# A change to a kernel

A Trainium2 kernel in Tile for eight cores. Each change is traced through the code before it is run; then its result is given, and at the end why.

## The reference

~~~python
import numpy as np
import jax
import jax.numpy as jnp
def _softmax(x, axis=-1):
    return jax.nn.softmax(x, axis=axis)
def _gelu(x):
    return jax.nn.gelu(x, approximate=True)
def _silu(x):
    return jax.nn.silu(x)
def _sigmoid(x):
    return jax.nn.sigmoid(x)
def _layernorm(x, axis=-1, eps=1e-05):
    m = jnp.mean(x, axis=axis, keepdims=True)
    v = jnp.var(x, axis=axis, keepdims=True)
    return (x - m) / jnp.sqrt(v + eps)
def _scatter_add(tgt, idx, src, axis=0):
    return tgt.at[idx].add(src)
def _segment_sum(src, seg, n):
    return jax.ops.segment_sum(src, seg, n)
kernel_name = 'mk_seq_preln_d1_jaxref_r8_8ba3ef'
def setup_float32(seed: int=0):
    np.random.seed(seed)
    _w = jnp.asarray
    def _L0_attn_setup():
        import jax, jax.numpy as jnp
        import numpy as np
        B, S, IN_DIM, D_MODEL, NUM_HEADS = (4, 256, 128, 128, 16)
        HEAD_DIM = D_MODEL // NUM_HEADS
        CAUSAL = True
        NEG = -9000000000000000.0
        def _xavier(key, shape):
            fan_out, fan_in = shape
            limit = (6.0 / (fan_in + fan_out)) ** 0.5
            return jax.random.uniform(key, shape, jnp.float32, -limit, limit)
        key = jax.random.key(0)
        ks = jax.random.split(key, 5)
        x = jax.random.normal(ks[0], (B, S, IN_DIM), jnp.float32)
        Wq = _xavier(ks[1], (D_MODEL, IN_DIM))
        Wk = _xavier(ks[2], (D_MODEL, IN_DIM))
        Wv = _xavier(ks[3], (D_MODEL, IN_DIM))
        Wo = _xavier(ks[4], (D_MODEL, D_MODEL))
        bq = jnp.zeros((D_MODEL,), jnp.float32)
        bk = jnp.zeros((D_MODEL,), jnp.float32)
        bv = jnp.zeros((D_MODEL,), jnp.float32)
        bo = jnp.zeros((D_MODEL,), jnp.float32)
        return {'x': x, 'Wq': Wq, 'bq': bq, 'Wk': Wk, 'bk': bk, 'Wv': Wv, 'bv': bv, 'Wo': Wo, 'bo': bo}
    _L0_attn_in = _L0_attn_setup()
    def _L0_ffn_setup():
        import jax, jax.numpy as jnp
        import numpy as np
        D_MODEL, FF_DIM = (128, 256)
        N_SHARED, N_ROUTED, TOP_K = (1, 8, 2)
        BATCH, SEQ = (2, 256)
        key = jax.random.key(0)
        ks = jax.random.split(key, 8)
        init = lambda k, shape: jax.random.normal(k, shape, jnp.float32) * 0.02
        x = jax.random.normal(ks[0], (BATCH, SEQ, D_MODEL), jnp.float32)
        Wg = init(ks[1], (D_MODEL, N_ROUTED))
        Ws1 = init(ks[2], (D_MODEL, FF_DIM))
        Ws3 = init(ks[3], (D_MODEL, FF_DIM))
        Ws2 = init(ks[4], (FF_DIM, D_MODEL))
        We1 = init(ks[5], (N_ROUTED, D_MODEL, FF_DIM))
        We3 = init(ks[6], (N_ROUTED, D_MODEL, FF_DIM))
        We2 = init(ks[7], (N_ROUTED, FF_DIM, D_MODEL))
        return {'x': x, 'Wg': Wg, 'Ws1': Ws1, 'Ws3': Ws3, 'Ws2': Ws2, 'We1': We1, 'We3': We3, 'We2': We2}
    _L0_ffn_in = _L0_ffn_setup()
    _d = {'L0_attn_x': _L0_attn_in['x'], 'L0_attn_Wq': _L0_attn_in['Wq'], 'L0_attn_bq': _L0_attn_in['bq'], 'L0_attn_Wk': _L0_attn_in['Wk'], 'L0_attn_bk': _L0_attn_in['bk'], 'L0_attn_Wv': _L0_attn_in['Wv'], 'L0_attn_bv': _L0_attn_in['bv'], 'L0_attn_Wo': _L0_attn_in['Wo'], 'L0_attn_bo': _L0_attn_in['bo'], 'L0_ffn_Wg': _L0_ffn_in['Wg'], 'L0_ffn_Ws1': _L0_ffn_in['Ws1'], 'L0_ffn_Ws3': _L0_ffn_in['Ws3'], 'L0_ffn_Ws2': _L0_ffn_in['Ws2'], 'L0_ffn_We1': _L0_ffn_in['We1'], 'L0_ffn_We3': _L0_ffn_in['We3'], 'L0_ffn_We2': _L0_ffn_in['We2']}
    _x0 = _d['L0_attn_x']
    _d['L0_attn_x'] = jax.random.normal(jax.random.fold_in(jax.random.key(0), 1), (4, 1024, 128), dtype=_x0.dtype)
    del _x0
    return _d
def reference_float32(L0_attn_x, L0_attn_Wq, L0_attn_bq, L0_attn_Wk, L0_attn_bk, L0_attn_Wv, L0_attn_bv, L0_attn_Wo, L0_attn_bo, L0_ffn_Wg, L0_ffn_Ws1, L0_ffn_Ws3, L0_ffn_Ws2, L0_ffn_We1, L0_ffn_We3, L0_ffn_We2):
    def _L0_attn_ref(x, Wq, bq, Wk, bk, Wv, bv, Wo, bo):
        import jax, jax.numpy as jnp
        import numpy as np
        B, S, IN_DIM, D_MODEL, NUM_HEADS = (4, 256, 128, 128, 16)
        HEAD_DIM = D_MODEL // NUM_HEADS
        CAUSAL = True
        NEG = -9000000000000000.0
        def _xavier(key, shape):
            fan_out, fan_in = shape
            limit = (6.0 / (fan_in + fan_out)) ** 0.5
            return jax.random.uniform(key, shape, jnp.float32, -limit, limit)
        batch, seq, _ = x.shape
        q = x @ Wq.T + bq
        k = x @ Wk.T + bk
        v = x @ Wv.T + bv
        def split(t):
            return t.reshape(batch, seq, NUM_HEADS, HEAD_DIM).transpose(0, 2, 1, 3)
        q, k, v = (split(q), split(k), split(v))
        scores = jnp.einsum('bhqd,bhkd->bhqk', q, k) / jnp.sqrt(jnp.float32(HEAD_DIM))
        if CAUSAL:
            mask = jnp.tril(jnp.ones((seq, seq), bool))
            scores = jnp.where(mask, scores, jnp.float32(NEG))
        attn = jax.nn.softmax(scores, axis=-1)
        out = jnp.einsum('bhqk,bhkd->bhqd', attn, v)
        out = out.transpose(0, 2, 1, 3).reshape(batch, seq, D_MODEL)
        return out @ Wo.T + bo
    def _L0_ffn_ref(x, Wg, Ws1, Ws3, Ws2, We1, We3, We2):
        import jax, jax.numpy as jnp
        import numpy as np
        D_MODEL, FF_DIM = (128, 256)
        N_SHARED, N_ROUTED, TOP_K = (1, 8, 2)
        BATCH, SEQ = (2, 256)
        B, S, d = x.shape
        E = Wg.shape[1]
        xf = x.reshape(-1, d)
        T = xf.shape[0]
        gates = jax.nn.sigmoid(xf @ Wg)
        vals, idx = jax.lax.top_k(gates, TOP_K)
        vals = vals / vals.sum(axis=-1, keepdims=True)
        w = jnp.zeros((T, E), x.dtype).at[jnp.arange(T)[:, None], idx].add(vals)
        shared = jax.nn.silu(xf @ Ws1) * (xf @ Ws3) @ Ws2
        h = jax.nn.silu(jnp.einsum('td,edf->tef', xf, We1)) * jnp.einsum('td,edf->tef', xf, We3)
        routed = jnp.einsum('tef,efd,te->td', h, We2, w)
        out = (shared + routed) / (N_SHARED + TOP_K)
        return out.reshape(B, S, d)
    x = L0_attn_x
    x = x + _L0_attn_ref(_layernorm(x, axis=-1), L0_attn_Wq, L0_attn_bq, L0_attn_Wk, L0_attn_bk, L0_attn_Wv, L0_attn_bv, L0_attn_Wo, L0_attn_bo)
    x = x + _L0_ffn_ref(_layernorm(x, axis=-1), L0_ffn_Wg, L0_ffn_Ws1, L0_ffn_Ws3, L0_ffn_Ws2, L0_ffn_We1, L0_ffn_We3, L0_ffn_We2)
    return x
_drawn_inputs = setup_float32
def setup_float32(seed=0):
    import zlib
    import numpy as np
    out = dict(_drawn_inputs(seed))
    spreads = {'L0_attn_bq': (0.0, 0.664),
     'L0_attn_bk': (0.0, 0.8),
     'L0_attn_bv': (0.0, 0.1),
     'L0_attn_bo': (0.0, 0.1)}
    factors = {'L0_ffn_Wg': 8.0,
     'L0_ffn_Ws1': 8.0,
     'L0_ffn_Ws3': 8.0,
     'L0_ffn_Ws2': 8.0,
     'L0_ffn_We1': 8.0,
     'L0_ffn_We3': 8.0,
     'L0_ffn_We2': 8.0}
    for name, (base, spread) in spreads.items():
        noise = np.random.default_rng([zlib.crc32(name.encode()), seed]).standard_normal(out[name].shape)
        drawn = base * np.exp(spread * noise) if base else spread * noise
        out[name] = jnp.asarray(drawn.astype(out[name].dtype))
    for name, factor in factors.items():
        out[name] = (out[name] * factor).astype(out[name].dtype)
    return out
def setup_inputs():
    return {k: jnp.asarray(v).astype(jnp.bfloat16) for k, v in setup_float32(0).items()}
def reference(**inputs):
    out = reference_float32(**{k: v.astype(jnp.float32) for k, v in inputs.items()})
    return jax.tree.map(lambda v: v.astype(jnp.bfloat16), out)
~~~

## The kernel

This version passes the check below.

~~~python
from contextlib import ExitStack
import ml_dtypes
import numpy as np
from concourse import bass, mybir
BF = mybir.dt.bfloat16
FH = mybir.dt.float16
F32 = mybir.dt.float32
ACT = mybir.ActivationFunctionType
ALU = mybir.AluOpType
ENG = mybir.EngineType
EPS = 1e-5
H, NS = 16, 4
MASKED = -60000.0
SCALE = 1.0 / float(np.sqrt(8.0))
def input_shard_spec():
    return {"L0_attn_x": (("core_a", "core_b"), None, None)}
def kernel(tc, ins, outs):
    nc = tc.nc
    out = outs[0]
    x = ins["L0_attn_x"]
    par = nc.gpsimd.partition_id() & 1
    par_pe = {}
    k = np.arange(128)[:, None]
    i = np.arange(64)[None, :]
    masks = np.stack([np.where(k <= 2 * i + p, 0.0, MASKED) for p in range(2)], 0).astype(np.float16)
    mask_d = nc.inline_tensor(masks, name="causal_masks")
    hm = np.zeros((128, H, 128), np.float16)
    for h in range(H):
        hm[8 * h : 8 * h + 8, h, :] = 1.0
    hm_d = nc.inline_tensor(hm, name="head_masks")
    eyes = np.stack([np.eye(128, dtype=ml_dtypes.bfloat16).view(np.float16), np.eye(128, dtype=np.float16)], 1)
    id_d = nc.inline_tensor(eyes, name="idents_bf_fh")
    sel = np.zeros((8, 8, 128), np.float16)
    for e in range(8):
        sel[e, e, :] = 1.0
    sel_d = nc.inline_tensor(sel, name="expert_sel")
    with ExitStack() as st:
        cp = st.enter_context(tc.sbuf_pool(name="const", bufs=1))
        wk = st.enter_context(tc.sbuf_pool(name="work", bufs=2))
        pp = st.enter_context(tc.sbuf_pool(name="probs", bufs=8))
        sm = st.enter_context(tc.sbuf_pool(name="small", bufs=4))
        psS = st.enter_context(tc.psum_pool(name="psS", bufs=2))
        psA = st.enter_context(tc.psum_pool(name="psA", bufs=1))
        tl = st.enter_context(tc.sbuf_pool(name="tail", bufs=8))
        x4 = st.enter_context(tc.sbuf_pool(name="x2", bufs=NS))
        psH = st.enter_context(tc.psum_pool(name="psH", bufs=2))
        x_sb = cp.tile([128, 8, 128], BF, name="x_sb")
        xv = x[0].rearrange("(s p) d -> p s d", p=128)
        idents = cp.tile([128, 2, 128], FH, name="idents")
        ident, idh = idents[:, 0, :].bitcast(BF), idents[:, 1, :]
        wraw = cp.tile([128, 4, 128], BF, name="wraw")
        bqk = cp.tile([128, 2], BF, name="bqk")
        hmask = cp.tile([128, H, 128], FH, name="hmask")
        bvo = cp.tile([128, 2, 128], BF, name="bvo")
        cmask = cp.tile([128, 64], FH, name="cmask")
        xq = cp.tile([128, NS, 128], BF, name="xq")
        wg = cp.tile([128, 8], BF, name="wg")
        esel = cp.tile([8, 8, 128], FH, name="esel")
        w1 = cp.tile([128, 9, 256], BF, name="w1")
        w3 = cp.tile([128, 9, 256], BF, name="w3")
        w2 = cp.tile([128, 9, 2, 128], BF, name="w2")
        def attn_in(nm):
            return ins["L0_attn_" + nm]
        def ffn_in(nm):
            return ins["L0_ffn_" + nm]
        nc.sync.dma_start(out=x_sb[:, 0:2, :], in_=xv[:, 0:2, :])
        nc.scalar.dma_start(out=idents[:], in_=id_d[:, :, :])
        nc.sync.dma_start(out=wraw[:, 0, :], in_=attn_in("Wq")[:, :])
        nc.scalar.dma_start(out=wraw[:, 1, :], in_=attn_in("Wk")[:, :])
        nc.sync.dma_start(out=hmask[:, 0:8, :], in_=hm_d[:, 0:8, :])
        nc.sync.dma_start(out=bqk[:, 0:1], in_=attn_in("bq")[:, None])
        nc.sync.dma_start(out=bqk[:, 1:2], in_=attn_in("bk")[:, None])
        nc.gpsimd.dma_start(out=cmask[:], in_=mask_d[bass.ds(par, 1), :, :].rearrange("o k i -> (o k) i"))
        nc.sync.dma_start(out=x_sb[:, 2:4, :], in_=xv[:, 2:4, :])
        nc.sync.dma_start(out=wraw[:, 2, :], in_=attn_in("Wv")[:, :])
        nc.sync.dma_start(out=bvo[:, 0, :], in_=attn_in("bv")[None, :].to_broadcast([128, 128]))
        nc.sync.dma_start(out=hmask[:, 8:16, :], in_=hm_d[:, 8:16, :])
        nc.sync.dma_start(out=x_sb[:, 4:8, :], in_=xv[:, 4:8, :])
        nc.sync.dma_start(out=wraw[:, 3, :], in_=attn_in("Wo")[:, :])
        nc.sync.dma_start(out=bvo[:, 1, :], in_=attn_in("bo")[None, :].to_broadcast([128, 128]))
        nc.gpsimd.dma_start(
            out=xq[:], in_=x[0].rearrange("(j p t) d -> p j t d", p=128, t=2)[:, :, bass.ds(par, 1), :].rearrange("p j t d -> p j (t d)")
        )
        nc.sync.dma_start(out=wg[:], in_=ffn_in("Wg")[:, :])
        nc.sync.dma_start(out=esel[:], in_=sel_d[:, :, :])
        nc.sync.dma_start(out=w1[:, 8, :], in_=ffn_in("Ws1")[:, :])
        nc.sync.dma_start(out=w3[:, 8, :], in_=ffn_in("Ws3")[:, :])
        nc.sync.dma_start(out=w2[:, 8], in_=ffn_in("Ws2").rearrange("(c f) d -> f c d", f=128))
        nc.sync.dma_start(out=w1[:, 0:8, :], in_=ffn_in("We1").rearrange("e d f -> d e f"))
        nc.sync.dma_start(out=w3[:, 0:8, :], in_=ffn_in("We3").rearrange("e d f -> d e f"))
        for c in range(2):
            nc.sync.dma_start(out=w2[:, 0:8, c, :], in_=ffn_in("We2").rearrange("e (c f) d -> c f e d", f=128)[c])
        nhalf = cp.tile([128, 8], F32, name="nhalf")
        vaug = cp.tile([128, 8, H, 9], BF, name="vaug")
        bqkf = cp.tile([128, 2], F32, name="bqkf")
        idf = cp.tile([128, 128], F32, name="idf")
        wT = cp.tile([128, 3, 128], BF, name="wT")
        woT = cp.tile([128, 128], F32, name="woT")
        epst = cp.tile([128, 1], F32, name="epst")
        xn = cp.tile([128, 8, 128], FH, name="xn")
        xT = cp.tile([128, 8, 128], FH, name="xT")
        kT = cp.tile([128, 8, 128], FH, name="kT")
        qm = [cp.tile([128, H, 128], FH, name=f"qm{j}") for j in range(NS)]
        mv = cp.tile([128, 8, 2], F32, name="mv")
        rstd = cp.tile([128, 8], F32, name="rstd")
        xb = cp.tile([128, NS, 128], F32, name="xb")
        osb = [cp.tile([128, 128], BF, name=f"osb{j}") for j in range(NS)]
        every = [cp.tile([128, 8, 128], BF, name=f"every{j}") for j in range(NS)]
        xTq = xT[:].rearrange("p s t -> p (s t)").rearrange("p (j i t) -> p j i t", j=NS, t=2)
        sched = tc.manual_schedule(engines={ENG.PE, ENG.Activation, ENG.DVE, ENG.Pool})
        st.enter_context(sched)
        qs = {}
        def bn(src, mvt):
            stt = sm.tile([128, 6], F32, name="bnst")
            nc.vector.bn_stats(stt[:], src)
            nc.vector.bn_aggr(mvt, stt[:])
        def p_stats(j):
            stt = sm.tile([128, 2, 6], F32, name="bnst2")
            for n in range(2):
                nc.vector.bn_stats(stt[:, n, :], x_sb[:, 2 * j + n, :])
            for n in range(2):
                nc.vector.bn_aggr(mv[:, 2 * j + n, :], stt[:, n, :])
        def p_rstd_pool(j):
            sl = slice(2 * j, 2 * j + 2)
            ve = sm.tile([128, 2], F32, name="ve")
            nc.vector.tensor_scalar_add(ve[:], mv[:, sl, 1], EPS)
            nc.gpsimd.tensor_tensor(rstd[:, sl], ve[:], nhalf[:, 0:2], ALU.pow)
        def p_xn(j, eng):
            for s in (2 * j, 2 * j + 1):
                eng.tensor_scalar(xn[:, s, :], x_sb[:, s, :], mv[:, s, 0:1], rstd[:, s : s + 1], ALU.subtract, ALU.mult)
        def p_xT_mm(j):
            pt = psH.tile([128, 2, 128], FH, tag="hg", name="pt")
            for s in (2 * j, 2 * j + 1):
                nc.tensor.transpose(pt[:, s - 2 * j, :], xn[:, s, :], idh)
            return pt
        def p_xT_cp(j, pt):
            nc.vector.tensor_copy(xT[:, 2 * j : 2 * j + 2, :], pt[:])
        def p_qk_mm(j):
            pk = psH.tile([128, 512], F32, tag="hg", name="pk")
            nc.tensor.matmul(pk[:, 0:128], wT[:, 0, :], xTq[:, j, :, bass.ds(par_pe[0], 1)], start=True, stop=True)
            nc.tensor.matmul(pk[:, 256:512], wT[:, 1, :], xT[:, 2 * j : 2 * j + 2, :], start=True, stop=True)
            return pk
        def p_qk_cp(j, pk):
            q = wk.tile([128, 128], FH, name="q")
            qs[j] = q
            nc.vector.tensor_scalar_add(q[:], pk[:, 0:128], bqkf[:, 0:1])
            kp = pk[:, 256:512].rearrange("p (s t) -> p s t", s=2)
            kt = kT[:, 2 * j : 2 * j + 2, :]
            if j < 2:
                nc.scalar.activation(kt, kp, ACT.Identity, bias=bqkf[:, 1:2])
            else:
                nc.vector.tensor_scalar_add(kt, kp, bqkf[:, 1:2])
        def p_qm(j, eng, h0, n):
            eng.tensor_tensor(qm[j][:, h0 : h0 + n, :], qs[j][:].unsqueeze(1).to_broadcast([128, n, 128]), hmask[:, h0 : h0 + n, :], ALU.mult)
        def p_v_mm(j):
            pv_ = psH.tile([128, 2, 128], F32, tag="hg", name="pvp")
            for s in (2 * j, 2 * j + 1):
                nc.tensor.matmul(pv_[:, s - 2 * j, :], xT[:, s, :], wT[:, 2, :], start=True, stop=True)
            return pv_
        def p_v_cp(j, pv_):
            for s in (2 * j, 2 * j + 1):
                nc.vector.tensor_tensor(
                    vaug[:, s, :, 0:8],
                    pv_[:, s - 2 * j, :].rearrange("p (h d) -> p h d", h=H),
                    bvo[:, 0, :].rearrange("p (h d) -> p h d", h=H),
                    ALU.add,
                )
        def p_wT_mm(n):
            pw = psH.tile([128, 128], BF, tag="hg", name="pw")
            nc.tensor.transpose(pw[:], wraw[:, n, :], ident)
            return pw
        def p_wT_cp(n, pw):
            nc.vector.tensor_copy(woT[:] if n == 3 else wT[:, n, :], pw[:])
        units = []
        for j in range(NS):
            order = [2 * j, 2 * j + 1] + list(range(2 * j))
            for kb in order:
                if kb == 2 * j + 1:
                    units.append((j, kb, list(range(16)), 64))
                else:
                    units.append((j, kb, list(range(8)), 0))
                    units.append((j, kb, list(range(8, 16)), 0))
        n_u = len(units)
        s_tiles, p_tiles, pv_t = {}, {}, {}
        last_of = {j: max(u for u in range(n_u) if units[u][0] == j) for j in range(NS)}
        pv_left = {j: sum(len(un[2]) for un in units if un[0] == j) for j in range(NS)}
        pv_first = {j: True for j in range(NS)}
        def e_qk(u):
            j, kb, heads, c0 = units[u]
            n = len(heads)
            s = psS.tile([128, 1024], F32, tag="S", name="S")
            s_tiles[u] = s
            for g in range(2):
                hs = heads[g * n // 2 : (g + 1) * n // 2]
                m = kb >= 2 * j
                nc.tensor.matmul(
                    s[:, 512 * g : 512 * (g + 1)], kT[:, kb, :], qm[j][:, hs[0] : hs[-1] + 1, c0:128], start=True, stop=not m
                )
                if m:
                    sv = s[:, 512 * g : 512 * (g + 1)].rearrange("p (h q) -> p h q", h=n // 2)[:, :, 0:64]
                    nc.tensor.matmul(sv, idh, cmask[:].unsqueeze(1).to_broadcast([128, n // 2, 64]), start=False, stop=True)
        def e_exp(u):
            j, kb, heads, c0 = units[u]
            n, w = len(heads), 128 - c0
            p = pp.tile([128, n, w], BF, tag="P", name="P")
            p_tiles[u] = p
            nc.scalar.activation(p[:], s_tiles.pop(u)[:].rearrange("p (h q) -> p h q", h=n), ACT.Exp, scale=SCALE)
        def e_pv(u):
            j, kb, heads, c0 = units[u]
            if j not in pv_t:
                pv_t[j] = psA.tile([128, H, 9], F32, tag="pv", name="pv")
            p = p_tiles.pop(u)
            for a, h in enumerate(heads):
                pv_left[j] -= 1
                nc.tensor.matmul(
                    pv_t[j][c0:128, h, :], p[:, a, :], vaug[:, kb, h, :], start=pv_first[j], stop=pv_left[j] == 0, skip_group_check=True
                )
                pv_first[j] = False
        x1s, x2Ts, ys = {}, {}, {}
        def misc(shape, dt, name):
            return psA.tile(shape, dt, tag="misc", name=name)
        attn = {}
        def normalise(j):
            pv = pv_t[j]
            rl = sm.tile([128, H], F32, name="rl")
            a = wk.tile([128, H, 8], F32, name="a")
            attn[j] = a
            return [
                lambda: nc.vector.reciprocal(rl[:], pv[:, :, 8]),
                lambda: nc.vector.tensor_tensor(a[:], pv[:, :, 0:8], rl[:].unsqueeze(2).to_broadcast([128, H, 8]), ALU.mult),
            ]
        def g_post(j):
            a = attn[j]
            yield []
            pt = misc([128, 128], F32, "pat")
            nc.tensor.transpose(pt[:], a[:].rearrange("p h d -> p (h d)"), idf[:])
            yield None
            aT = wk.tile([128, 128], F32, name="aT")
            yield [lambda: nc.vector.tensor_copy(aT[:], pt[:])]
            po = misc([128, 128], F32, "po")
            nc.tensor.matmul(po[:], aT[:], woT[:], start=True, stop=True)
            yield None
            x1 = tl.tile([128, 128], F32, tag="x1", name="x1")
            x1s[j] = x1
            mv2 = sm.tile([128, 2], F32, name="mv2")
            stt = sm.tile([128, 6], F32, name="bnst")
            ve = sm.tile([128, 1], F32, name="ve2")
            yield [
                lambda: nc.vector.tensor_tensor(x1[:], po[:], xb[:, j, :], ALU.add),
                lambda: nc.vector.bn_stats(stt[:], x1[:]),
                lambda: nc.vector.bn_aggr(mv2[:], stt[:]),
                lambda: nc.vector.tensor_scalar_add(ve[:], mv2[:, 1:2], EPS),
            ]
            r2 = sm.tile([128, 1], F32, name="r2")
            nc.gpsimd.tensor_tensor(r2[:], ve[:], nhalf[:, 0:1], ALU.pow)
            yield None
            xn2 = wk.tile([128, 128], FH, name="xn2")
            x2T = x4.tile([128, 9, 128], FH, tag="x2T", name="x2T")
            x2Ts[j] = x2T
            yield [lambda: nc.vector.tensor_scalar(xn2[:], x1[:], mv2[:, 0:1], r2[:], ALU.subtract, ALU.mult)]
            pt2 = misc([128, 128], FH, "pt2")
            nc.tensor.transpose(pt2[:], xn2[:], idh)
            yield None
            yield [lambda: nc.vector.tensor_copy(x2T[:, 8, :], pt2[:])]
            pg = misc([128, 8], F32, "pg")
            pgs[j] = pg
            nc.tensor.matmul(pg[:], x2T[:, 8, :], wg[:], start=True, stop=True)
            yield None
        pgs, ths = {}, {}
        def e_gate(j):
            ths[j] = sm.tile([128, 8], F32, name="th")
            nc.scalar.activation(ths[j][:], pgs.pop(j)[:], ACT.Tanh, scale=0.5)
        def topk(th, dt):
            g = sm.tile([128, 8], F32, name="g")
            m8 = sm.tile([128, 8], F32, name="m8")
            den = sm.tile([128, 1], F32, name="den")
            rest = sm.tile([128, 8], F32, name="rest")
            rden = sm.tile([128, 1], F32, name="rden")
            seln = sm.tile([128, 8], F32, name="seln")
            wgt = sm.tile([128, 8], dt, name="wgt")
            return wgt, [
                lambda: nc.vector.tensor_scalar(g[:], th[:], 0.5, 0.5, ALU.mult, ALU.add),
                lambda: nc.vector.max(m8[:], g[:]),
                lambda: nc.vector.memset(m8[:, 2:8], -1.0),
                lambda: nc.vector.tensor_tensor(den[:], m8[:, 0:1], m8[:, 1:2], ALU.add),
                lambda: nc.vector.match_replace(rest[:], m8[:], g[:], 0.0),
                lambda: nc.vector.reciprocal(rden[:], den[:]),
                lambda: nc.vector.tensor_tensor(seln[:], g[:], rest[:], ALU.subtract),
                lambda: nc.vector.tensor_scalar(wgt[:], seln[:], rden[:], None, ALU.mult),
            ]
        def g_route(j):
            yield []
            yield None
            wgt, ops = topk(ths[j], FH)
            yield ops[:4]
            yield None
            yield ops[4:]
            pwt = misc([8, 128], FH, "pwt")
            nc.tensor.transpose(pwt[:], wgt[:], idh)
            yield None
            wgT = sm.tile([8, 128], FH, name="wgT")
            yield [lambda: nc.vector.tensor_copy(wgT[:], pwt[:])]
            x2T = x2Ts[j]
            for c in range(2):
                pb = misc([128, 4, 128], F32, "pb")
                for e in range(4):
                    nc.tensor.matmul(pb[:, e, :], esel[:, 4 * c + e, :], wgT[:], start=True, stop=True)
                yield None
                yield [
                    lambda pb=pb, c=c: nc.vector.tensor_tensor(
                        x2T[:, 4 * c : 4 * c + 4, :], pb[:], x2T[:, 8, :].unsqueeze(1).to_broadcast([128, 4, 128]), ALU.mult
                    )
                ]
            yield None
        def mm_h(o, j, e):
            for f in range(2):
                nc.tensor.matmul(o[:, f, :], w1[:, e, 128 * f : 128 * f + 128], x2Ts[j][:, 8, :], start=True, stop=True)
        def mm_g(o, j, e):
            for f in range(2):
                nc.tensor.matmul(o[:, f, :], w3[:, e, 128 * f : 128 * f + 128], x2Ts[j][:, e, :], start=True, stop=True)
        def mm_y(j, b, e, first, last):
            for f in range(2):
                nc.tensor.matmul(ys[j][:], b[:, f, :], w2[:, e, f, :], start=first and f == 0, stop=last and f == 1)
        prods = {}
        def wide_h(s, j, es):
            for n, e in enumerate(es):
                mm_h(s[:, n], j, e)
        def wide_g(s, j, es):
            for n, e in enumerate(es):
                mm_g(s[:, n], j, e)
        def wide_silu(h, es):
            a = tl.tile([128, len(es), 2, 128], BF, tag="tsilu", name="tsilu")
            nc.scalar.activation(a[:], h[:, 0 : len(es)], ACT.Silu)
            return a
        def wide_prod(a, g, j, es, k):
            b = tl.tile([128, len(es), 2, 128], BF, tag="tprod", name="tprod")
            nc.vector.scalar_tensor_tensor(b[:], a[:], k, g[:, 0 : len(es)], ALU.mult, ALU.mult)
            for n, e in enumerate(es):
                prods[j, e] = b[:, n]
        JOBS = ((8,), (0, 1), (2, 3), (4, 5), (6, 7))
        def phase2():
            jobs = [(j, es) for j in range(NS) for es in JOBS]
            posts.append(g_slot_post(NS - 1))
            def e_y(j, es):
                if es == JOBS[0]:
                    ys[j] = psA.tile([128, 128], F32, tag="pv", name="y")
                for e in es:
                    mm_y(j, prods[j, e], e, e == 8, e == 7)
                if es == JOBS[-1]:
                    nc.vector.scalar_tensor_tensor(osb[j][:], ys[j][:], 1.0 / 3.0, x1s[j][:], ALU.mult, ALU.add)
                    send(j)
            for op in normalise(NS - 1):
                op()
            prev = None
            for n, (j, es) in enumerate(jobs):
                if n % 3 < 2:
                    s = psS.tile([128, 2, 2, 2, 128], F32, tag="S", name="hgw")
                    h, g = s[:, 0], s[:, 1]
                else:
                    h, g = [psH.tile([128, 2, 2, 128], F32, tag="hg", name="hgw2")[:] for _ in range(2)]
                if state["posts"] == "pe" and posts:
                    resume(posts)
                    state["posts"] = "dve"
                for i in list(pgs):
                    e_gate(i)
                wide_h(h, j, es)
                wide_g(g, j, es)
                a = wide_silu(h, es)
                if n >= 2:
                    e_y(*jobs[n - 2])
                if posts:
                    for op in resume(posts) or ():
                        op()
                    state["posts"] = "pe"
                if prev:
                    wide_prod(*prev)
                prev = (a, g, j, es, 1.0)
            assert not posts
            wide_prod(*prev)
            for n in (2, 1):
                e_y(*jobs[-n])
        ov = out.rearrange("b (j p t) d -> j p b t d", j=NS, t=2)
        def send(j):
            inc = cc.remote_dma_broadcast_einops(every[j][:], osb[j][:], remote_sem=cc.sems[j], repeat="R p f -> S p R f")
            cc.wait_inc(cc.sems[j], inc, acquire=[every[j][:]])
            nc.sync.dma_start(out=ov[j], in_=every[j][:].rearrange("p (b t) d -> p b t d", t=2))
        cc = st.enter_context(tc.collective(replica_groups=[list(range(8))], shared_outs=[e[:] for e in every], sems=NS))
        warm = cp.tile([128, 512], FH, name="warm")
        nc.vector.memset(warm[:], 0.0)
        nc.vector.memset(epst[:], EPS)
        nc.gpsimd.memset(nhalf[:], -0.5)
        nc.gpsimd.memset(vaug[:, :, :, 8:9], 1.0)
        nc.gpsimd.tensor_copy(idf[:], ident)
        wps = psA.tile([128, 512], F32, tag="misc", name="wps")
        def warm_up(n, w=512):
            for _ in range(n):
                nc.tensor.matmul(wps[:, 0:w], warm[:, 0:128], warm[:, 0:w], start=True, stop=True)
        warm_up(4)
        par_pe[0] = nc.tensor.partition_id() & 1
        warm_up(1)
        p_stats(0)
        sd = sm.tile([128, 2], F32, name="sd")
        nc.scalar.activation(sd[:], mv[:, 0:2, 1], ACT.Sqrt, bias=epst[:])
        nc.vector.reciprocal(rstd[:, 0:2], sd[:])
        pw = psH.tile([128, 2, 128], BF, tag="hg", name="pwqk")
        for n in range(2):
            nc.tensor.transpose(pw[:, n, :], wraw[:, n, :], ident)
            warm_up(3, 128)
        nc.scalar.copy(wT[:, 0:2, :], pw[:])
        nc.scalar.preload_act_table(ACT.Exp)
        p_xn(0, nc.vector)
        pt = p_xT_mm(0)
        warm_up(4, 128)
        p_xT_cp(0, pt)
        p_stats(1)
        p_rstd_pool(1)
        nc.vector.tensor_copy(bqkf[:], bqk[:])
        pk = p_qk_mm(0)
        warm_up(4)
        p_qk_cp(0, pk)
        p_qm(0, nc.vector, 0, 4)
        p_qm(0, nc.vector, 4, 4)
        e_qk(0)
        p_xn(1, nc.vector)
        pt = p_xT_mm(1)
        p_qm(0, nc.vector, 8, 8)
        e_qk(1)
        p_xT_cp(1, pt)
        pk = p_qk_mm(1)
        e_exp(0)
        e_exp(1)
        p_qk_cp(1, pk)
        e_qk(2)
        pw = p_wT_mm(2)
        p_qm(1, nc.vector, 0, 4)
        p_qm(1, nc.vector, 4, 4)
        p_wT_cp(2, pw)
        pvp = p_v_mm(0)
        p_qm(1, nc.vector, 8, 8)
        p_stats(2)
        p_rstd_pool(2)
        p_v_cp(0, pvp)
        p_xn(2, nc.vector)
        def g_prologue():
            yield []
            pt2 = p_xT_mm(2)
            pw = p_wT_mm(3)
            yield None
            nc.gpsimd.tensor_tensor(xb[:], xq[:], bvo[:, 1, :].unsqueeze(1).to_broadcast([128, NS, 128]), ALU.add)
            yield [lambda: p_xT_cp(2, pt2), lambda: p_wT_cp(3, pw)]
            pk2 = p_qk_mm(2)
            pvp1 = p_v_mm(1)
            yield None
            yield [lambda: p_qk_cp(2, pk2), lambda: p_v_cp(1, pvp1)]
            p_qm(2, nc.gpsimd, 0, 4)
            p_qm(2, nc.gpsimd, 4, 4)
            pvp2 = p_v_mm(2)
            yield None
            yield [lambda: p_v_cp(2, pvp2), lambda: p_stats(3)]
            p_qm(2, nc.gpsimd, 8, 4)
            p_qm(2, nc.gpsimd, 12, 4)
            p_rstd_pool(3)
            yield None
            yield [lambda: p_xn(3, nc.vector)]
            pt3 = p_xT_mm(3)
            yield None
            yield [lambda: p_xT_cp(3, pt3)]
            pk3 = p_qk_mm(3)
            yield None
            yield [lambda: p_qk_cp(3, pk3)]
            p_qm(3, nc.gpsimd, 0, 4)
            pvp3 = p_v_mm(3)
            yield None
            yield [lambda: p_v_cp(3, pvp3)]
            for g in range(4, H, 4):
                p_qm(3, nc.gpsimd, g, 4)
                yield None
                yield []
            yield None
        def g_slot_post(j):
            yield from g_post(j)
            yield from g_route(j)
        def resume(queue):
            while queue:
                r = next(queue[0], "end")
                if r != "end":
                    return r
                queue.pop(0)
            return None
        def weave(streams):
            streams = [list(x) for x in streams if x]
            while streams:
                for x in streams:
                    x.pop(0)()
                streams = [x for x in streams if x]
        pros, posts = [g_prologue()], []
        pend_pv, fin = [], []
        state = {"pros": "dve", "posts": "dve"}
        def pe_phase(name, queue):
            if state[name] == "pe" and queue:
                resume(queue)
                state[name] = "dve"
                return []
            if queue:
                r = resume(queue)
                if queue:
                    state[name] = "pe"
                return r or []
            return []
        for u in range(n_u):
            for j in list(pgs):
                e_gate(j)
            if u > 1:
                e_exp(u)
            if 3 <= u + 1 < n_u:
                e_qk(u + 1)
            streams = [normalise(j) for j in fin]
            posts.extend(g_slot_post(j) for j in fin)
            fin = []
            post_ops = pe_phase("posts", posts)
            if state["posts"] == "dve" and posts:
                post_ops = pe_phase("posts", posts)
            weave([pe_phase("pros", pros)])
            weave([[f for x in streams for f in x]])
            weave([post_ops])
            fresh = any(w >= 0 and units[w][0] != units[u][0] for w in (u - 1, u - 2))
            pend_pv.append((u + (3 if fresh else 2 if u < 8 else 1), u))
            for dl, v in sorted(pend_pv):
                if dl <= u:
                    e_pv(v)
                    pend_pv.remove((dl, v))
                    if pv_left[units[v][0]] == 0 and units[v][0] < NS - 1:
                        fin.append(units[v][0])
        nc.scalar.preload_act_table_set("silu_and_others")
        for dl, v in sorted(pend_pv):
            e_pv(v)
        phase2()
~~~

## The check

Each version is built for the chip and then run in the instruction-level simulator with its race detector on. The run must end, and the outputs must be finite and agree with the reference within bounds. A version can fail by a data race, a semaphore race, a deadlock, NaN or inf, wrong values, a read of memory that it has not written, or a refusal by the build. The simulator fills memory that was never written with NaN and refuses most reads of bytes that still belong to an earlier tile. Tile gives a tile its slot at its first write; tiles of one tag take their slots in the order in which the code first writes them, while other ready work may be reordered; a deadlock over slots is found when the kernel is built. The race detector takes semaphore waits and drains, with what follows from them, as order. Queue order serves between TensorE's matmuls and transposes, except in the row-tile case below; on another engine it does not order a compute instruction's write after an earlier compute instruction's read, whatever the distance. It also counts as data races, when nothing orders them, two engines on one PSUM bank and 32-partition quadrant, reads included; two matmuls from different row tiles of one tiling mode into one bank and quadrant; and two Pool instructions in which different Q7 cores both read or both write the same 16 partitions, the cores being counted from each operand's start partition. A wait on an engine's compute instruction covers its earlier compute instructions. Most reads of SBUF or PSUM bytes last written under another tensor's name are refused, padding included.

## Change 1, to the kernel above

~~~diff
--- before.py
+++ after.py
@@ -30,7 +30,7 @@
     hm_d = nc.inline_tensor(hm, name="head_masks")
     eyes = np.stack([np.eye(128, dtype=ml_dtypes.bfloat16).view(np.float16), np.eye(128, dtype=np.float16)], 1)
     id_d = nc.inline_tensor(eyes, name="idents_bf_fh")
-    sel = np.zeros((8, 8, 128), np.float16)
+    sel = np.zeros((128, 8, 128), np.float16)
     for e in range(8):
         sel[e, e, :] = 1.0
     sel_d = nc.inline_tensor(sel, name="expert_sel")
@@ -39,11 +39,10 @@
         wk = st.enter_context(tc.sbuf_pool(name="work", bufs=2))
         pp = st.enter_context(tc.sbuf_pool(name="probs", bufs=8))
         sm = st.enter_context(tc.sbuf_pool(name="small", bufs=4))
-        psS = st.enter_context(tc.psum_pool(name="psS", bufs=2))
+        psS = st.enter_context(tc.psum_pool(name="psS", bufs=3))
         psA = st.enter_context(tc.psum_pool(name="psA", bufs=1))
         tl = st.enter_context(tc.sbuf_pool(name="tail", bufs=8))
         x4 = st.enter_context(tc.sbuf_pool(name="x2", bufs=NS))
-        psH = st.enter_context(tc.psum_pool(name="psH", bufs=2))
         x_sb = cp.tile([128, 8, 128], BF, name="x_sb")
         xv = x[0].rearrange("(s p) d -> p s d", p=128)
         idents = cp.tile([128, 2, 128], FH, name="idents")
@@ -55,7 +54,8 @@
         cmask = cp.tile([128, 64], FH, name="cmask")
         xq = cp.tile([128, NS, 128], BF, name="xq")
         wg = cp.tile([128, 8], BF, name="wg")
-        esel = cp.tile([8, 8, 128], FH, name="esel")
+        esel = cp.tile([128, 8, 128], FH, name="esel")
+        wgtw = [cp.tile([128, 128], FH, name=f"wgtw{j}") for j in range(NS)]
         w1 = cp.tile([128, 9, 256], BF, name="w1")
         w3 = cp.tile([128, 9, 256], BF, name="w3")
         w2 = cp.tile([128, 9, 2, 128], BF, name="w2")
@@ -129,14 +129,14 @@
             for s in (2 * j, 2 * j + 1):
                 eng.tensor_scalar(xn[:, s, :], x_sb[:, s, :], mv[:, s, 0:1], rstd[:, s : s + 1], ALU.subtract, ALU.mult)
         def p_xT_mm(j):
-            pt = psH.tile([128, 2, 128], FH, tag="hg", name="pt")
+            pt = psS.tile([128, 2, 128], FH, tag="S", name="pt")
             for s in (2 * j, 2 * j + 1):
                 nc.tensor.transpose(pt[:, s - 2 * j, :], xn[:, s, :], idh)
             return pt
         def p_xT_cp(j, pt):
             nc.vector.tensor_copy(xT[:, 2 * j : 2 * j + 2, :], pt[:])
         def p_qk_mm(j):
-            pk = psH.tile([128, 512], F32, tag="hg", name="pk")
+            pk = psS.tile([128, 512], F32, tag="S", name="pk")
             nc.tensor.matmul(pk[:, 0:128], wT[:, 0, :], xTq[:, j, :, bass.ds(par_pe[0], 1)], start=True, stop=True)
             nc.tensor.matmul(pk[:, 256:512], wT[:, 1, :], xT[:, 2 * j : 2 * j + 2, :], start=True, stop=True)
             return pk
@@ -153,7 +153,7 @@
         def p_qm(j, eng, h0, n):
             eng.tensor_tensor(qm[j][:, h0 : h0 + n, :], qs[j][:].unsqueeze(1).to_broadcast([128, n, 128]), hmask[:, h0 : h0 + n, :], ALU.mult)
         def p_v_mm(j):
-            pv_ = psH.tile([128, 2, 128], F32, tag="hg", name="pvp")
+            pv_ = psS.tile([128, 2, 128], F32, tag="S", name="pvp")
             for s in (2 * j, 2 * j + 1):
                 nc.tensor.matmul(pv_[:, s - 2 * j, :], xT[:, s, :], wT[:, 2, :], start=True, stop=True)
             return pv_
@@ -166,7 +166,7 @@
                     ALU.add,
                 )
         def p_wT_mm(n):
-            pw = psH.tile([128, 128], BF, tag="hg", name="pw")
+            pw = psS.tile([128, 128], BF, tag="S", name="pw")
             nc.tensor.transpose(pw[:], wraw[:, n, :], ident)
             return pw
         def p_wT_cp(n, pw):
@@ -270,14 +270,14 @@
         def e_gate(j):
             ths[j] = sm.tile([128, 8], F32, name="th")
             nc.scalar.activation(ths[j][:], pgs.pop(j)[:], ACT.Tanh, scale=0.5)
-        def topk(th, dt):
+        def topk(th, j):
             g = sm.tile([128, 8], F32, name="g")
             m8 = sm.tile([128, 8], F32, name="m8")
             den = sm.tile([128, 1], F32, name="den")
             rest = sm.tile([128, 8], F32, name="rest")
             rden = sm.tile([128, 1], F32, name="rden")
             seln = sm.tile([128, 8], F32, name="seln")
-            wgt = sm.tile([128, 8], dt, name="wgt")
+            wgt = wgtw[j][:, 0:8]
             return wgt, [
                 lambda: nc.vector.tensor_scalar(g[:], th[:], 0.5, 0.5, ALU.mult, ALU.add),
                 lambda: nc.vector.max(m8[:], g[:]),
@@ -286,19 +286,21 @@
                 lambda: nc.vector.match_replace(rest[:], m8[:], g[:], 0.0),
                 lambda: nc.vector.reciprocal(rden[:], den[:]),
                 lambda: nc.vector.tensor_tensor(seln[:], g[:], rest[:], ALU.subtract),
-                lambda: nc.vector.tensor_scalar(wgt[:], seln[:], rden[:], None, ALU.mult),
+                lambda: nc.vector.tensor_scalar(wgt, seln[:], rden[:], None, ALU.mult),
             ]
         def g_route(j):
             yield []
             yield None
-            wgt, ops = topk(ths[j], FH)
+            yield []
+            yield None
+            wgt, ops = topk(ths[j], j)
             yield ops[:4]
             yield None
             yield ops[4:]
-            pwt = misc([8, 128], FH, "pwt")
-            nc.tensor.transpose(pwt[:], wgt[:], idh)
-            yield None
-            wgT = sm.tile([8, 128], FH, name="wgT")
+            pwt = misc([128, 128], FH, "pwt")
+            nc.tensor.transpose(pwt[:], wgtw[j][:], idh)
+            yield None
+            wgT = sm.tile([128, 128], FH, name="wgT")
             yield [lambda: nc.vector.tensor_copy(wgT[:], pwt[:])]
             x2T = x2Ts[j]
             for c in range(2):
@@ -353,11 +355,8 @@
                 op()
             prev = None
             for n, (j, es) in enumerate(jobs):
-                if n % 3 < 2:
-                    s = psS.tile([128, 2, 2, 2, 128], F32, tag="S", name="hgw")
-                    h, g = s[:, 0], s[:, 1]
-                else:
-                    h, g = [psH.tile([128, 2, 2, 128], F32, tag="hg", name="hgw2")[:] for _ in range(2)]
+                s = psS.tile([128, 2, 2, 2, 128], F32, tag="S", name="hgw")
+                h, g = s[:, 0], s[:, 1]
                 if state["posts"] == "pe" and posts:
                     resume(posts)
                     state["posts"] = "dve"
@@ -391,6 +390,8 @@
         nc.gpsimd.memset(nhalf[:], -0.5)
         nc.gpsimd.memset(vaug[:, :, :, 8:9], 1.0)
         nc.gpsimd.tensor_copy(idf[:], ident)
+        for j in range(NS):
+            nc.gpsimd.memset(wgtw[j][:], 0.0)
         wps = psA.tile([128, 512], F32, tag="misc", name="wps")
         def warm_up(n, w=512):
             for _ in range(n):
@@ -402,7 +403,7 @@
         sd = sm.tile([128, 2], F32, name="sd")
         nc.scalar.activation(sd[:], mv[:, 0:2, 1], ACT.Sqrt, bias=epst[:])
         nc.vector.reciprocal(rstd[:, 0:2], sd[:])
-        pw = psH.tile([128, 2, 128], BF, tag="hg", name="pwqk")
+        pw = psS.tile([128, 2, 128], BF, tag="S", name="pwqk")
         for n in range(2):
             nc.tensor.transpose(pw[:, n, :], wraw[:, n, :], ident)
             warm_up(3, 128)
@@ -454,11 +455,11 @@
             yield [lambda: p_qk_cp(2, pk2), lambda: p_v_cp(1, pvp1)]
             p_qm(2, nc.gpsimd, 0, 4)
             p_qm(2, nc.gpsimd, 4, 4)
-            pvp2 = p_v_mm(2)
-            yield None
-            yield [lambda: p_v_cp(2, pvp2), lambda: p_stats(3)]
             p_qm(2, nc.gpsimd, 8, 4)
             p_qm(2, nc.gpsimd, 12, 4)
+            pvp2 = p_v_mm(2)
+            yield None
+            yield [lambda: p_v_cp(2, pvp2), lambda: p_stats(3)]
             p_rstd_pool(3)
             yield None
             yield [lambda: p_xn(3, nc.vector)]
@@ -508,12 +509,12 @@
                 return r or []
             return []
         for u in range(n_u):
+            if u > 1:
+                e_exp(u)
             for j in list(pgs):
                 e_gate(j)
-            if u > 1:
-                e_exp(u)
-            if 3 <= u + 1 < n_u:
-                e_qk(u + 1)
+            if 3 <= u + 2 < n_u:
+                e_qk(u + 2)
             streams = [normalise(j) for j in fin]
             posts.extend(g_slot_post(j) for j in fin)
             fin = []
~~~

### Trace

1. Hunks in order.
   - `sel` grows to 128 rows.
   - `psS` goes from 2 to 3 bufs and `psH` is removed.
   - `esel` becomes `[128, 8, 128]`, and four `wgtw{j}` tiles `[128,128]` FH are added.
   - `pt`, `pk`, `pvp`, `pw` and `pwqk` move to tag `S`.
   - `topk` writes `wgtw[j][:, 0:8]`.
   - `g_route` gains one `[]`/`None` pair, and `pwt`/`wgT` become 128 rows.
   - Phase 2 takes every `h`, `g` from one `S` tile.
   - Pool memsets zero `wgtw`.
   - Two `p_qm(2)` calls move ahead of `p_v_mm(2)`.
   - In the main loop `e_exp` precedes `e_gate`, and `e_qk(u + 2)` replaces `e_qk(u + 1)`.

2. PSUM space. `S` is 4096 B, two banks, times 3 = 6. `pv` has one bank and `misc` has one (`wps` and `pb` are 2048 B). The total is 8 of 8 banks, and every pool fits. The `wgtw` tiles add 4 × 256 B of SBUF; `esel` and `wgT` keep their bytes per partition. The growth is small.

3. Units. j=0: u 0-2. j=1: u 3-9. j=2: u 10-20. j=3: u 21-35, so `n_u` = 36. `3 <= u + 2 < n_u` issues `e_qk(3)` at u=1 and `e_qk(35)` at u=33. Units 0, 1 and 2 are issued before the loop. Each unit is issued once, before its `e_exp`.

4. Does the earlier `e_qk` read a `qm` or `kT` before its writer is in the program? The prologue generator does PE work at odd u and DVE work at even u: u=1 `pt2`,`pw3`; u=3 `pk2`,`pvp1`; u=4 `p_qk_cp(2)`; u=5 all four `p_qm(2)` and `pvp2`; u=6 `p_v_cp(2)`; u=7 rstd; u=8 `p_xn(3)`; u=9 `pt3`; u=11 `pk3`; u=12 `p_qk_cp(3)`; u=13 `p_qm(3,0)` and `pvp3`; u=15, 17, 19 the other three `p_qm(3)`.
   - `e_qk(10)` and `e_qk(11)` come at u=8 and 9; both halves of `qm[2]` were written at u=5.
   - `e_qk(21)` at u=19 needs heads 0-7, from u=13 and 15.
   - `e_qk(22)` at u=20 needs heads 8-15, from u=17 and 19. This is the tight one, by one unit.
   - `kT` blocks 6 and 7 are from u=12.
   - `e_qk(3)` needs `qm[1]` and `kT` block 2, both written before the loop.

5. Do three `S` slots deadlock before the loop? The first writes are pwqk, pt0, pk0, S0, pt1, S1, pk1, S2, pw2, pvp0. S0 follows the release of pwqk by the ACT copy. pk1 needs pt1 or another slot; `p_xT_cp(1)` depends on nothing that PE does later. S2 and pw2 need pt1, S0 or S1, freed by the DVE copy or by `e_exp(0)` and `e_exp(1)`, whose inputs already exist. There is no cycle.

6. In the loop more than three tiles can be wanted at once.
   - u=1: S2 may still be held, then S3, pt2 and pw3 are asked for. The fourth waits for `e_exp(2)`, which stands later in the code but on ACT. It needs only S2, a `P` slot and earlier ACT work.
   - u=2: S4 waits for `p_xT_cp(2)`, `p_wT_cp(3)` or `e_exp(3)`. The DVE copies need pt2 and pw3, which precede S4 on PE.
   - u=3: pvp1 waits for `e_exp(4)`, whose S4 is already issued on PE.
   - u=4: S6 waits for `p_qk_cp(2)`, `p_v_cp(1)` or `e_exp(5)`; none needs S6.
   - u=5: S6, S7, pvp2 are three. u=9, 11 and 13 likewise hold two scores and one prologue tile.
   - Strict rotation of the slots leads to the same exps or copies, each fed by earlier PE work. `P` has 8 slots, and `e_pv` lags by at most 3.

   Each wait points to an instruction that can run.

7. Phase 2. Job n writes an `S` tile, and `wide_prod` of job n-1 runs in iteration n. The tile of job n-3 was released by a product in iteration n-2, so a slot is there. `h = s[:, 0]` and `g = s[:, 1]` are 2048 B each, one bank each, so ACT on `h` and PE on `g` use different banks.

8. Does the extra yield make the posts too late? One post now spans 12 steps. j=0 starts at u=5 and ends at 17; j=1 runs 17 to 29. j=2 is queued at u=22, starts at 29 and reaches step 6 at u=35, ending at n=5 in phase 2. j=3 runs n=5 to n=17.
   - Copying into `x2Ts[3][:, 8]` is step 4, n=9; job 15 reads it.
   - The first multiply (e 0-3) is step 10, after the matmuls of n=15; job 16 reads e=0,1.
   - The second is at n=16; job 18 reads e=4,5.
   - `assert not posts` holds, since the queue empties at n=17 of 19.
   - j=2 data are complete at n=5; its jobs start at n=10.

9. Gates. `pg` is step 5, and `e_gate` follows in the next u (or the same n) before `topk(ths[j], j)` at step 7. `misc` has one slot; the next tile after `pg` is `pwt`, so the gate releases it. Putting `e_exp(u)` first makes the gate wait only for S(u), already on PE. No circular wait exists.

10. `attn` tiles `a` (2 bufs): a2, written at u=22, takes the slot of a0, read at u=6. a3 takes that of a1, read at u=18. The `pv` slot: `normalise` for j runs at u=5, 11, 22, and the next `e_pv` of j+1 comes at u=6, 13, 24. Nothing is overwritten early.

11. New operands. `wgtw[j]` is wholly zeroed by Pool under its own name before DVE writes columns 0-7 of that tile, a tracked WAW. The 128×128 transpose is FH to FH; `pwt` has all rows written. Rows 8-127 are zero, and `esel` rows 8-127 are zeros loaded from `sel_d`, so the K=128 contraction gives the same broadcast weight without NaN. The Trainium skill's "PSUM — Partial Sum Buffer" bars Pool only from PSUM; these memsets are in SBUF and start at partition 0, so each core keeps its own partitions.

12. Races. `pwt` and `pb` use one `misc` slot, with Tile ordering PE after the DVE reader. `pt`-sized tiles in two-bank slots share no bank with another live tile. Their readers take only written columns: `pk` 0:128 and 256:512, `pvp` all 256. Each `e_exp` reads 1024 columns, all written.

13. Forecast: a pass. The riskiest new access is `e_qk(22)` at u=20 reading heads 12-15 of `qm[3]`, closed by `p_qm(3, nc.gpsimd, g, 4)` at u=19. Next is the fourth `S` request at u=1 and u=3, closed by `e_exp(2)` and `e_exp(4)`, which depend on no later PE work. Some doubt remains over how the build orders a slot whose release stands later in the code.

Verdict before the run: it passes the check (chance of passing: 86 in 100).

### Result

The version passed the check.

## Why change 1 passed

A near version gave wrong values:

~~~text
AssertionError: relative error 5.272375e-01 > 2e-2
assert 0.527237548344726 < 0.02
~~~

From that version to this one:

~~~diff
--- before.py
+++ after.py
@@ -31,5 +31,5 @@
     eyes = np.stack([np.eye(128, dtype=ml_dtypes.bfloat16).view(np.float16), np.eye(128, dtype=np.float16)], 1)
     id_d = nc.inline_tensor(eyes, name="idents_bf_fh")
-    sel = np.zeros((8, 8, 128), np.float16)
+    sel = np.zeros((128, 8, 128), np.float16)
     for e in range(8):
         sel[e, e, :] = 1.0
@@ -83,5 +83,5 @@
         )
         nc.sync.dma_start(out=wg[:], in_=ffn_in("Wg")[:, :])
-        nc.sync.dma_start(out=esel[0:8], in_=sel_d[:, :, :])
+        nc.sync.dma_start(out=esel[:], in_=sel_d[:, :, :])
         nc.sync.dma_start(out=w1[:, 8, :], in_=ffn_in("Ws1")[:, :])
         nc.sync.dma_start(out=w3[:, 8, :], in_=ffn_in("Ws3")[:, :])
@@ -292,4 +292,6 @@
             yield []
             yield None
+            yield []
+            yield None
             wgt, ops = topk(ths[j], j)
             yield ops[:4]
@@ -389,5 +391,4 @@
         nc.gpsimd.memset(vaug[:, :, :, 8:9], 1.0)
         nc.gpsimd.tensor_copy(idf[:], ident)
-        nc.gpsimd.memset(esel[:], 0.0)
         for j in range(NS):
             nc.gpsimd.memset(wgtw[j][:], 0.0)
@@ -509,8 +510,8 @@
             return []
         for u in range(n_u):
+            if u > 1:
+                e_exp(u)
             for j in list(pgs):
                 e_gate(j)
-            if u > 1:
-                e_exp(u)
             if 3 <= u + 2 < n_u:
                 e_qk(u + 2)
~~~

The place most open to damage is the selector that spreads each expert's weight over 128 partitions, now a K=128 contraction: `nc.tensor.matmul(pb[:, e, :], esel[:, 4 * c + e, :], wgT[:], start=True, stop=True)`. Rows 8 to 127 of `esel` must be finite, and row e must still hold its ones. `sel = np.zeros((128, 8, 128), np.float16)` with `nc.sync.dma_start(out=esel[:], in_=sel_d[:, :, :])` gives both in one write, and nothing writes `esel` afterwards. The other operand is clean too: each `wgtw[j]` is zeroed before `topk` fills columns 0 to 7.

The near version loaded only `esel[0:8]`, and later in the code ran `nc.gpsimd.memset(esel[:], 0.0)`. Tile keeps overlapping writes in code order, so the zeros landed last and erased the loaded ones. Every `pb` became 0, so `x2T[:, 0:8]` and all routed products became 0. Only attention and the shared expert remained: finite, ordered and wrong, which fits "relative error 5.272375e-01". The message names no tensor, but the other differing lines, the extra yield and the `e_exp`/`e_gate` order, change no value: in both versions the gate is issued before `topk` reads `ths[j]`. The deciding rule, the later of two overlapping writes wins, follows from the code's order.

On a chip. No chip run of this version is shown, and a pass in the simulator leaves that open.

The trace in hindsight. Step 11 decided it: `esel` comes whole from `sel_d`, and `wgtw` is zeroed before its columns are written. Step 8, counting from 0, holds one slip: "j=2 data are complete at n=5". Index 6 falls at u=35, index 7 at n=0, and the second multiply, index 11, at n=4; n=5 brings only the last `yield None`. Its jobs start at n=10, so nothing changes. The unit ranges, the prologue schedule to u=19, the 12 steps, the 8 banks and the `pv` and `a` reuse recount correctly. The pass settles the doubt in steps 6 and 13 about slots whose release stands later in the code: this build found no deadlock with three `S` slots.

To carry over. When an operand is padded to 128 rows, list every write to it in code order, loads included, and check that the zero fill comes before the data or that one load supplies both.
